# A change to a kernel

A Trainium2 kernel in raw Bass. Each change is traced through the code before it is run; then its result is given, and at the end why.

## The inputs

The reference program's inputs, by name, type and shape:

~~~text
x: float32 [625, 1024]
src: int32 [10625]
dst: int32 [10625]
edge_type_8: int32 [10625]
edge_weight: float32 [10625]
L0_gnn_W: float32 [1024, 1024]
L0_mix_Wq: float32 [1024, 1024]
L0_mix_Wk: float32 [1024, 1024]
L0_mix_Wv: float32 [1024, 1024]
L0_mix_proj: float32 [1024, 256]
L0_ffn_router_w: float32 [1024, 16]
L0_ffn_router_b: float32 [16]
L0_ffn_w_gate: float32 [16, 1024, 1408]
L0_ffn_w_up: float32 [16, 1024, 1408]
L0_ffn_w_down: float32 [16, 1408, 1024]
L0_ffn_sw_gate: float32 [1024, 1408]
L0_ffn_sw_up: float32 [1024, 1408]
L0_ffn_sw_down: float32 [1408, 1024]
L1_gnn_weight: float32 [8, 1024, 1024]
L1_gnn_root: float32 [1024, 1024]
L1_gnn_bias: float32 [1024]
L1_gnn_w_gate: float32 [2048, 1024]
L1_gnn_b_gate: float32 [1024]
L1_mix_Wqkv: float32 [1024, 3072]
L1_mix_bqkv: float32 [3072]
L1_mix_Wout: float32 [1024, 1024]
L1_mix_bout: float32 [1024]
L1_mix_omega: float32 [64, 256]
L1_ffn_w_router: float32 [1024, 8]
L1_ffn_w1: float32 [8, 1024, 64]
L1_ffn_w3: float32 [8, 1024, 64]
L1_ffn_w2: float32 [8, 64, 1024]
L1_ffn_ws1: float32 [1024, 64]
L1_ffn_ws3: float32 [1024, 64]
L1_ffn_ws2: float32 [64, 1024]
~~~

## The kernel

This version passes the check below. Parts that the changes do not touch are left out, as marked.

~~~python
import concourse.bass as bass
from concourse import mybir
ALU = mybir.AluOpType
ACT = mybir.ActivationFunctionType
F32 = mybir.dt.float32
F32R = mybir.dt.float32r
BF16 = mybir.dt.bfloat16
I32 = mybir.dt.int32
U32 = mybir.dt.uint32
U16 = mybir.dt.uint16
I16 = mybir.dt.int16
AX = mybir.AxisListType.X
N, D, T, TP = 625, 1024, 5, 125
# ... lines 14 to 16 left out
NG, GC = 32, 3
NW = NG * GC
NCB = NW // 2
NR, NH, NS = 6, 3, 6
# ... lines 21 to 33 left out
        self.name, self.sem, self.step, self.n, self.at = name, nc.alloc_semaphore(name), step, 0, {}
    def up(self, *keys):
        self.n += self.step
        for k in keys:
            self.at[k] = self.n
        return self.sem, self.step
# ... lines 40 to 50 left out
    def wait_ge(self, sig, *key):
        v = sig.n if not key else sig.at.get(key[0], 0) if self.counting else sig.at[key[0]]
        if v > self.had.get(sig.name, 0):
            self.e.wait_ge(sig.sem, v)
            self.had[sig.name] = v
class Banks:
    def __init__(self, nc):
        self.ps = nc.alloc_psum_tensor("ps", [128, 8, 512], F32)
# ... lines 59 to 61 left out
        self.next, self.held, self.group, self.need, self.outs = 0, set(), {}, {}, {}
# ... lines 63 to 65 left out
        for key, got in self.group.items():
# ... lines 67 to 71 left out
    def take(self, key, n=1, wide=1):
        got, at = [], self.next
# ... lines 74 to 87 left out
        self.group[key] = got
        return got
    def before(self, key, i=None):
        return self.need[key][i] if i is not None else [x for y in self.need[key] for x in y]
    def out(self, key, i=0, tag=None):
        self.outs.setdefault((key, i), []).append(tag)
        return self.emptied[self.group[key][i]].sem, 1
    def done(self, key, i=0, tag=None):
        return self.emptied[self.group[key][i]], (key, i, tag)
    def empty(self, key, i=0):
        return self.emptied[self.group[key][i]], ("all", key, i)
    def one(self, b, rows=128, a=0, n=512):
        return self.ps[0:rows, b, a:a + n]
# ... lines 101 to 106 left out
class Chunk:
    def __init__(self, key, src, n, region, keep=None, pool=False, raw=None, part=0, with_it=()):
        self.key, self.src, self.n, self.region, self.keep, self.pool, self.raw = key, src, n, region, keep, pool, raw
        self.part, self.with_it = part, with_it
class Weights:
# ... lines 112 to 116 left out
    def add_two(self, keys, src, n, region):
        self.add(keys[0], src, n, region, with_it=keys[1:])
        self.add(keys[1], src, n, region, part=1)
    def place_loads(self, raws, highs):
        mine = [c for c in self.all if c.region == 1]
        last_in, held, load = {}, {}, -1
        for i, c in enumerate(mine):
            if not c.part:
# ... lines 125 to 132 left out
            at = slice(c.part * c.n, (c.part + 1) * c.n)
# ... lines 134 to 154 left out
    def due(self, key, done, ahead=None):
# ... lines 156 to 161 left out
class Memory:
# ... lines 163 to 165 left out
    def at(self, name, off, n, dt=F32):
        assert off % 32 == 0 and off + n * (2 if dt in (BF16, U16, I16) else 4) <= self.size, (name, off, n)
        return self.nc.alloc_sbuf_tensor_at(name, [128, n], dt, offset=self.base + off)[:, :]
def mm(e, out, l, r, start, stop):
    return e.matmul(out, l, r, start=start, stop=stop, skip_group_check=True)
def mm3(e, outs, L, Rs, start, stop):
    k = len(outs)
    for part, (l, rp) in enumerate(((L[0], 0), (L[0], 1), (L[1], 0))):
        for i in range(k):
            ins = mm(e, outs[i], l, Rs[i][rp], start and part == 0, stop and part == 2)
    return ins
def mm_high(e, outs, L, highs, start):
    for l, first in ((L[0], start), (L[1], False)):
        for out, r in zip(outs, highs):
            mm(e, out, l, r, first, False)
def mm_low(e, outs, l, lows, stop):
    for out, r in zip(outs, lows):
        ins = mm(e, out, l, r, False, stop)
    return ins
def tt(e, out, x, y, op):
    return e.tensor_tensor(out, x, y, op)
# ... lines 187 to 196 left out
class Program:
    def __init__(self, nc, a, out):
# ... lines 199 to 208 left out
        self.ps = Banks(nc)
# ... lines 210 to 217 left out
        self.ident, self.iota = m["cst"][:, 0:128], m["cst"][:, 128:128 + NT]
# ... lines 219 to 221 left out
    def memory(self, nc):
# ... lines 223 to 232 left out
        def at(name, off, n, dt=F32):
            m[name] = M.at(name, off, n, dt)
        def pair(name, off, n):
            at(name + "_h", off, n, F32R)
            at(name + "_l", off + (n * 4 + 31) // 32 * 32, n, F32R)
        R1, R2, R3, U, W = self.oR1, self.oR2, self.oR3, self.oU, self.oW
# ... lines 239 to 284 left out
            pair(n, R1 + 20480 + i * 8000, 4 * S2)
            at(n, R1 + 20480 + i * 8000 + 4000, 4 * S2)
        pair("s5", R1 + 36480, 4 * TP)
        at("s5", R1 + 38496, 4 * TP)
        for i, n in enumerate(("s3", "s4")):
            pair(n, R3 + 16384 + i * 8000, 4 * S2)
            at(n, R3 + 16384 + i * 8000 + 4000, 4 * S2)
        places = {("B11", 0): W + 16384, ("B11", 1): W + 20480, ("T1", 0): W + 24576, ("T1", 1): W, ("T2", 0): W + 4096, ("T2", 1): W + 8192,
                  ("T4", 0): W + 12288, ("B12", 0): R3, ("B12", 1): R3 + 4096, ("B22", 0): R3 + 8192, ("B22", 1): U, ("B21", 0): U + 4096,
                  ("B21", 1): U + 8192, ("T4", 1): U + 12288}
        for (n, j), o in places.items():
            at(f"{n}_{j}", o, 1024)
            at(f"{n}_{j}_l", o, 1024, F32R)
        for j in range(2):
            at(f"T3_{j}", places["B12", j], 1024)
            at(f"T3_{j}_l", places["B12", j], 1024, F32R)
        at("vrow", U + 4096, 1024)
        at("bh0", R3 + 32384, 1024, F32R)
        at("bh2", U + 16384, 1024, F32R)
        at("csel0", R3, NCB * 128, BF16)
        at("csel1", U, NCB * 128, BF16)
        at("ohr", R3 + 12288, NW * 8, BF16)
        at("seb", R3 + 13824, NW * 4)
        at("gdst", R3 + 15360, NW, I32)
        at("ct", R3 + 36864, NW * 8)
        at("inv", R1 + 40512, T * 8)
        at("wrow", R3 + 36864, NW * 8)
# ... lines 312 to 319 stand in the diff
        pair("xe1", R3 + 6272, KD * C0)
        pair("heT", R3 + 12544, FB * C0)
        at("eg", R3 + 21184, F0)
        at("sg", R3 + 32448, NT)
        at("hf", R3 + 34976, NT)
        at("rlt0", R3, NT)
        at("eo", U, 1024)
        pair("hid", U + 4096, 2 * NT)
        at("hid2_h", R1 + 37888, NT, F32R)
        at("hid2_l", R3 + 37504, NT, F32R)
        for i in range(7):
            at(f"yg{i}", R3 + i * 4096 if i < 6 else R1, 1024)
        for i, n in enumerate(("zk", "zq")):
            pair(n, U + i * 10048, 2 * NT)
        pair("kp0", R3, 1280)
        pair("qp0", R3 + 10240, 1256)
        pair("va", R3 + 20320, 1280)
        pair("kw0", R3 + 30560, 256)
        at("et0", R3 + 32608, 1280)
        at("rt", R3 + 37728, 640)
        at("oT", R1, 8 * NT)
        at("vf", R1 + 17600, 640)
        pair("kp1", R1 + 20160, 1280)
        pair("qp1", R1 + 30400, 1256)
        for k in range(KD):
            o = (R1 + 20096 if k < 4 else R3) + (k % 4) * 5056
            at(f"oh{k}", o, NT, F32R)
# ... lines 347 to 353 left out
        pair("cwT", R3 + 25152, NT)
        at("sel", R3 + 30208, NF1 * 128, F32R)
        at("cwa", U, T * 128)
        at("sa", U + 2560, NT)
        for i in range(3):
            at(f"ga{i}", U + (5120, 10240, 12800)[i], NT)
        at("rlt1", U + 15360, NT)
        at("self", U + 7680, NF1 * 128)
        o = [self.oS]
        def small(name, n, dt=F32):
            at(name, o[0], n, dt)
            o[0] += (n * (2 if dt == BF16 else 4) + 31) // 32 * 32
        def spair(name, n):
            small(name + "_h", n, F32R)
            small(name + "_l", n, F32R)
        small("cst", 128 + NT)
        at("tri", R2 + 27232, 128)
        S0 = o[0]
        small("zrow", 128)
        small("ones", 128, F32R)
        small("trib", 128, BF16)
        small("oneb", 128, BF16)
        at("gh2", o[0], D, F32R)
        spair("om", 512)
        for i in range(NR):
            at(f"gr{i}", rows_at[2 + i], D)
            at(f"gl{i}", rows_at[2 + i], D, F32R)
# ... lines 381 to 388 stand in the diff
        at("se", B, NW * 4)
        pair("sw", B + 1984, NW)
        at("off", B + 2752, NG, I32)
        at("n32", B + 2880, T, I32)
        at("widx", B + 3040, EC, I32)
        at("idx", B + 3392, EC, I32)
        at("dat2", B + 3744, EC * 4)
        S1 = o[0]
        for n in ("srcf", "dstf", "typf", "w", "bk", "blk"):
            small(n, EC)
        small("dat", EC * 4)
        small("gblk", NG)
        small("goff", NG, I32)
        at("ei", R2 + 27776, 3 * EC, I32)
        for n in ("kvf0", "kvf1"):
            at(n, S1, 256)
            S1 += 1024
        at("cs", S1 - 2048, NW * 8)
        at("kw1_h", S0, 256, F32R)
        at("kw1_l", S1, 256, F32R)
        assert S1 + 1024 <= o[0]
        small("bcol", 7 * 8)
        small("st", T * 12)
        small("mv", T * 2)
        small("r0", T)
        small("r1", T)
        small("r2", T)
        small("nrm", T)
        small("shift", T)
        for i, (n, dt) in enumerate((("gidx", I32), ("gtl", F32), ("gw", F32))):
# ... lines 419 to 426 left out
        for n in ("vs", "sl", "pos", "wi", "sd", "sg_", "sdp"):
# ... lines 428 to 433 left out
    def s(self, name):
        if name not in self.sigs:
            self.sigs[name] = Sig(self.nc, name)
        return self.sigs[name]
# ... lines 438 to 442 left out
    def weights(self):
# ... lines 444 to 506 left out
        for h in range(2):
            for part in (1, 0):
                for i in range(4):
                    if (h, part, i) == (1, 0, 3):
                        W.add(("zgate", h, part, i), a["gate"][part, h, i], 1024, 3, keep=(m["zgp_h"], m["zgp_l"]))
                    else:
                        W.add(("zgate", h, part, i), a["gate"][part, h, i], 1024, 3)
# ... lines 514 to 602 left out
    def sync(self, e):
# ... lines 604 to 611 left out
        for c in self.W.all:
# ... lines 613 to 630 left out
            if c.part:
# ... lines 632 to 663 left out
    def a_high(self, q, key, ahead=None):
# ... lines 665 to 669 left out
    def a_place(self, q, c):
        if c.over:
            q.wait_ge(self.s("product"), c.over.key)
        elif c.key in (("rw1", 0), ("zgate", 1, 0, 3)):
            q.wait_ge(self.s("x_with"), ("bg", T - 1))
        elif c.key == ("w1", 0):
            q.wait_ge(self.s("summed"), (NW - 1, 1))
# ... lines 677 to 685 left out
    def v_low(self, q, key, ahead=None):
# ... lines 687 to 709 left out
    def t_first(self, q, L, keys):
        outs = {key: self.t_pair(q, key) for key in keys}
        for i in range(2):
            q.wait_ge(*self.ps.done(("ln", L, (2, T - 1)[i]), 1, "low"))
            both, _ = self.t_chunk(q, keys[0])
            for k in range(KD):
                for j in range(2):
                    ins = mm(q.e, outs[keys[0]][i], both[:, k * 128:(k + 1) * 128], self.Tk(k)[i][j], k == 0 and j == 0, k == KD - 1 and j == 1)
# ... lines 718 to 728 left out
    def t_trn(self, q, key, name="T"):
# ... lines 730 to 736 left out
        group = (name, *more, h)
# ... lines 738 to 748 left out
        group = (name, *more, h)
# ... lines 750 to 776 left out
        self.ps.held = set()
# ... lines 778 to 782 left out
    def v_add_x(self, q, group, h, stats=None):
# ... lines 784 to 807 left out
        self.ps.held = set(self.ps.take("Wk", 4))
# ... lines 809 to 815 left out
        self.ps.held = set()
    def t_feature(self, q, n, o):
        e, m, ps = q.e, self.m, self.ps
# ... lines 819 to 830 left out
    def t_count(self, q, name, nb, scan):
        e, m, ps = q.e, self.m, self.ps
# ... lines 833 to 838 left out
        mm(e, ps.one(b, TP, 0, nb), m["trib"][0:TP, 0:TP], tot, True, True)
        mm(e, ps.one(b, TP, 64, nb), m["oneb"][0:TP, 0:TP], tot, True, True).then_inc(*self.s("sort_sums").up(name))
# ... lines 841 to 874 left out
    def v_features(self, q):
# ... lines 876 to 894 left out
        stt(e, dat[:, :, 0], blk, -float(TP), srcf, ALU.mult, ALU.add)
# ... lines 896 to 907 left out
        end, base = self.v_ends(q, "weighted", T, 128 * GC, "wssc")
# ... lines 909 to 921 left out
        self.v_groups(q, end, m["o2"][0:1, 0:NG], m["off"][0:1, :], NT, "off")
    def v_buckets(self, q, nb, bucket, soh):
        q.wait_ge(self.s("sorted"))
        tt(q.e, self.m[soh][0:TP, :].rearrange("p (b c) -> p b c", b=nb), self.iota[0:TP, 0:nb].unsqueeze(2).to_broadcast([TP, nb, EC]),
           bucket.unsqueeze(1).to_broadcast([TP, nb, EC]), ALU.is_equal).then_inc(*self.s("sorted").up())
    def v_rank(self, q, name, a, b, soh, ssc):
        c = slice(a * EC, b * EC)
        q.wait_ge(self.s("sorted"))
        q.e.tensor_tensor_scan(self.m[ssc][0:TP, c], self.m["oneb"][0:TP, 0:1].to_broadcast([TP, (b - a) * EC]), self.m[soh][0:TP, c],
                               0.0, ALU.mult, ALU.add).then_inc(*self.s("sorted").up((name, "scan")))
    def v_ends(self, q, name, nb, size, scan):
        e, m, ps, S = q.e, self.m, self.ps, self.s("sorted")
        nch, end, base, n32, one, had = (m[n][0:TP, i:i + nb] for n, i in (("lg", 0), ("lg", nb), ("pr", 0), ("n32", 0), ("o1", 0), ("o2", 0)))
        group = ("counts", name)
        b = ps.group[group][0]
        before, total = ps.one(b, TP, 0, nb), ps.one(b, TP, 64, nb)
# ... lines 938 to 950 left out
        ts(e, nch, nch, 1.0, 1.0 / size, ALU.max, ALU.mult).then_inc(*S.up())
# ... lines 952 to 956 left out
        e.tensor_tensor_scan(end, one, nch, 0.0, ALU.mult, ALU.add).then_inc(*S.up())
# ... lines 958 to 960 left out
        ts(e, nch, nch, float(size), -1.0, ALU.mult, ALU.add).then_inc(*S.up())
# ... lines 962 to 964 left out
    def v_groups(self, q, end, at, off, unit, key):
        e, S = q.e, self.s("sorted")
        iota = self.iota[0:at.shape[0], 0:NG]
        end = end[0:at.shape[0], :]
        q.wait_ge(S)
        ts(e, at, iota, end[:, 0:1], None, ALU.is_ge).then_inc(*S.up())
        for b in range(1, T - 1):
            q.wait_ge(S)
            stt(e, at, iota, end[:, b:b + 1], at, ALU.is_ge, ALU.add).then_inc(*S.up())
        q.wait_ge(S)
        ts(e, off, at[0:1, :], float(unit), None, ALU.mult).then_inc(*S.up(key))
    def v_placed(self, q, name, a, b, base):
# ... lines 977 to 981 left out
        tt(e, st, of(ssc), base[:, a:b].unsqueeze(2).to_broadcast([TP, b - a, EC]), ALU.add).then_inc(*S.up())
        q.wait_ge(S)
        tt(e, st, st, of(soh), ALU.mult).then_inc(*S.up())
# ... lines 985 to 988 left out
    def v_index(self, q, pos, tmp, nch, idx, key):
# ... lines 990 to 992 left out
        ts(e, idx, pos, 1.0 / 128, 1.0 / 256 - 0.5, ALU.mult, ALU.add).then_inc(*S.up())
# ... lines 994 to 996 left out
        stt(e, pos, tmp, -128.0, pos, ALU.mult, ALU.add).then_inc(*S.up())
        q.wait_ge(S)
        stt(e, pos, pos, float(nch), tmp, ALU.mult, ALU.add).then_inc(*S.up())
        q.wait_ge(S)
        e.tensor_copy(idx, pos).then_inc(*S.up(key))
    def v_sort(self, q, step):
# ... lines 1003 to 1015 left out
        if step == 2:
            stt(e, dat[:, :, 0], typf, float(N), srcf, ALU.mult, ALU.add).then_inc(*S.up())
            stt(e, dat[:, :, 1], blk, -float(TP), dstf, ALU.mult, ALU.add).then_inc(*S.up())
            e.tensor_copy(dat[:, :, 2], dstf).then_inc(*S.up())
            e.tensor_copy(dat[:, :, 3], typf).then_inc(*S.up("dat2"))
        if step == 3:
            self.ends = self.v_ends(q, "related", T, 128 * GC, "ssc")
# ... lines 1023 to 1030 left out
    def p_sort(self, q):
# ... lines 1032 to 1040 left out
        for c in range(EC):
            if c == 30:
                e.dma_start(self.d_edges.rearrange("(p c) f -> p (c f)", p=128), m["none"]).then_inc(*self.landed("no_edges").up(1))
            to = bass.IndirectOffsetOnAxis(ap=m["widx"][0:TP, c:c + 1].bitcast(U32), axis=0)
            e.indirect_dma_start(self.d_wedges, to, m["dat"][0:TP, 4 * c:4 * c + 4], None).then_inc(*self.landed("weighted_edges").up(c))
# ... lines 1046 to 1048 left out
    def p_scatter(self, q, part):
        q.wait_ge(self.s("sorted"), "goff")
        for c in range(part * 10, min(part * 10 + 10, EC)):
            to = bass.IndirectOffsetOnAxis(ap=self.m["idx"][0:TP, c:c + 1].bitcast(U32), axis=0)
            q.e.indirect_dma_start(self.d_edges, to, self.m["dat2"][0:TP, 4 * c:4 * c + 4], None).then_inc(*self.landed("edges").up(c))
# ... lines 1054 to 1067 left out
        e, ps = q.e, self.ps
        buf, _ = self.layernorm_of(L)
        key = ("ln", L, t)
# ... lines 1071 to 1085 left out
    def a_normalize(self, q, L, t):
        m = self.m
        q.wait_ge(self.s("deviation"), (L, "shift", 3 if L and t > 2 else 0))
        q.e.activation(self.layernorm_of(L)[0][t], rows(self.x, T)[:, t, :], ACT.Identity, bias=m["shift"][0:TP, t:t + 1],
                       scale=m["nrm"][0:TP, t:t + 1]).then_inc(*self.s("normalized").up((L, t)))
# ... lines 1091 to 1116 left out
        ps = self.ps
# ... lines 1118 to 1127 left out
    def v_deviation(self, q, L, a, b):
# ... lines 1129 to 1134 left out
        tt(e, r1, r2, r2, ALU.mult).then_inc(*S.up())
        q.wait_ge(S)
        tt(e, r1, r1, r0, ALU.mult).then_inc(*S.up())
        q.wait_ge(S)
        ts(e, r1, r1, -0.5, 1.5, ALU.mult, ALU.add).then_inc(*S.up())
        q.wait_ge(S)
        tt(e, rs, r2, r1, ALU.mult).then_inc(*S.up())
        q.wait_ge(S)
        stt(e, shift, m["mv"][0:TP, 2 * a:2 * b:2], -1.0, rs, ALU.mult, ALU.mult).then_inc(*S.up((L, "shift", a)))
# ... lines 1144 to 1148 left out
        key = ("ln", L, t)
# ... lines 1150 to 1171 left out
    def v_layernorm(self, q, L):
# ... lines 1173 to 1178 left out
        ts(q.e, self.layernorm_of(L)[0][3], rows(self.x, T)[:, 3, :], self.m["mv"][0:TP, 6:7], self.m["nrm"][0:TP, 3:4],
           ALU.subtract, ALU.mult).then_inc(*self.s("normalized_by_vector").up((L, 3)))
# ... lines 1181 to 1190 left out
        m, ps = self.m, self.ps
# ... lines 1192 to 1202 left out
    def t_mix0(self, q):
        e, m, ps = q.e, self.m, self.ps
# ... lines 1205 to 1255 left out
        for t in range(T):
            for c in range(2):
                L = self.Tt(c, t, "qf")
                for j in range(2):
                    ins = mm(e, ps.one(b, TP, t * 100, 100), L[j], m["ones"][:, 0:100], c == 0 and j == 0, c == 1 and j == 1)
        ins.then_inc(*S.up("zs"))
    def t_num(self, q, h, t):
        m, ps = self.m, self.ps
        key = ("num", h, t)
# ... lines 1265 to 1276 left out
        group, h, _, x0, x1, hi, _ = piece
# ... lines 1278 to 1283 left out
        group, h, _, x0, x1, hi, _ = piece
        q.wait_ge(*self.ps.done(group, 0, h))
        q.e.activation(hi, x1, ACT.Copy).then_inc(*self.s("elu_high").up((*group, h)))
    def a_mix0(self, q):
        e, m, ps = q.e, self.m, self.ps
# ... lines 1289 to 1313 left out
        e.dma_start(self.ei[0:E0 * C0, :].rearrange("(p r) (c d) -> p (r c) d", p=112, d=128),
                    m["zrow"][0:112, :].unsqueeze(1).to_broadcast([112, 112, 128])).then_inc(*self.landed("no_tokens").up(0))
# ... lines 1316 to 1326 left out
        group, h, src, x0, x1, hi, lo = piece
        key = (*group, h)
# ... lines 1329 to 1337 left out
        e, ps = q.e, self.ps
        group, h, src, x0, x1, hi, lo = piece
        key = (*group, h)
# ... lines 1341 to 1346 left out
        e, m, ps = q.e, self.m, self.ps
# ... lines 1348 to 1394 left out
    def v_num(self, q, h, t):
        c = slice(t * D + h * 512, t * D + (h + 1) * 512)
        key = ("num", h, t)
        q.wait_ge(self.s("mix0_sums"), key)
        q.wait_ge(self.s("over_sum"), 0)
        stt(q.e, self.x[:, c], self.ps.one(self.ps.group[key][0], TP), self.m["nrm"][0:TP, t:t + 1], self.x[:, c], ALU.mult, ALU.add).then_inc(*self.ps.out(key))
        self.xd = self.ps.done(key)
    def t_adjacency(self, q):
        e, m, ps = q.e, self.m, self.ps
        for g in range(NG):
            outs = self.t_pair(q, ("weight", g))
            for c in range(g * GC, (g + 1) * GC):
                od = m[f"od{c % 14}"]
                q.wait_ge(self.s("targets"), c)
                for j, n in enumerate(("lh", "ll")):
                    q.wait_ge(self.s("sources_weighted"), (("high", "low")[j], c))
                    for h in range(2):
                        ins = mm(e, outs[h][0:TP], m[f"{n}{c % 4}"][:, 0:TP], od[:, h * H:(h + 1) * H], c == g * GC and j == 0, c == g * GC + GC - 1 and j == 1)
# ... lines 1413 to 1417 left out
    def a_adjacency(self, q):
        e, m, ps = q.e, self.m, self.ps
        for c in range(NW):
# ... lines 1421 to 1427 left out
            e.activation(lh, lc, ACT.Copy, scale=m["sw_h"][:, c:c + 1].bitcast(F32)).then_inc(*self.s("sources_weighted").up(("high", c)))
            e.activation(ll, lc, ACT.Copy, scale=m["sw_l"][:, c:c + 1].bitcast(F32)).then_inc(*self.s("sources_weighted").up(("low", c)))
    def v_targets(self, q, c):
# ... lines 1431 to 1435 left out
        ts(q.e, self.m[f"od{c % 14}"], self.iota, self.m["se"][:, 4 * c + 1:4 * c + 2], None, ALU.is_equal).then_inc(*self.s("targets").up(c))
    def v_adjacency(self, q):
        e, m, ps, regs = q.e, self.m, self.ps, self.regs
        for g in range(NG):
            if g % 2 and g < 4 * T - 4:
                self.v_num(q, g // 2 // T, g // 2 % T)
            for c in range(g * GC + 14, min(g * GC + 17, NW)):
                self.v_targets(q, c)
            if g % 8 == 0:
                q.wait_ge(self.s("sorted"), "off")
                e.reg_load(regs, m["off"][0:1, g:g + 8])
            q.wait_ge(self.s("chunk"), g * GC + GC - 1)
# ... lines 1448 to 1454 left out
    def p_adjacency(self, q):
# ... lines 1456 to 1459 left out
        for c in range(NW):
# ... lines 1461 to 1464 left out
            e.tensor_scalar(m[f"lc{c % 12}"], self.iota[:, 0:128], se[:, c, 0:1], None, ALU.is_equal).then_inc(*self.s("sources").up(c))
# ... lines 1466 to 1468 left out
        e, m, ps = q.e, self.m, self.ps
# ... lines 1470 to 1490 left out
        e, m, ps = q.e, self.m, self.ps
# ... lines 1492 to 1516 left out
    def t_route(self, q, R, step):
        e, m, ps = q.e, self.m, self.ps
        if step == 0:
# ... lines 1520 to 1522 left out
            for i, t in ((0, 2), (1, T - 1)):
                q.wait_ge(*ps.done(("ln", (1, 3)[R], t), 1, "low"))
                for k in range(KD):
                    for j in range(2):
                        ins = mm(e, outs[i], both[:, k * 128:(k + 1) * 128], self.Tk(k)[i][j], k == 0 and j == 0, k == KD - 1 and j == 1)
# ... lines 1528 to 1536 left out
        if step == 5 and R == 0:
# ... lines 1538 to 1541 left out
            for t in range(T):
                for u in range(t + 1):
                    l = m["trib"][0:TP, 0:TP] if u == t else m["oneb"][0:TP, 0:TP]
                    ins = mm(e, ps.one(b, TP, t * 16, 16), l, m["cb"][0:TP, u * 16:(u + 1) * 16], u == 0, u == t)
# ... lines 1546 to 1569 left out
    def v_route(self, q, R, step):
        e, m, ps, S = q.e, self.m, self.ps, self.s("routed")
# ... lines 1572 to 1574 left out
        wide = lambda z: z.unsqueeze(2).to_broadcast([TP, T, ne])
# ... lines 1576 to 1597 left out
        if step == 3:
# ... lines 1599 to 1603 left out
            tt(e, pr, pr, wide(m5), ALU.mult).then_inc(*S.up())
# ... lines 1605 to 1610 left out
        if step == 4:
# ... lines 1612 to 1614 left out
            iot = self.iota[0:TP, 0:ne].unsqueeze(1).to_broadcast([TP, T, ne])
            for k, n in enumerate(("o1", "o2")):
                o = m[n][0:TP, 0:T * ne].rearrange("p (t e) -> p t e", t=T)
                tt(e, o, iot, i8f[:, :, k:k + 1].to_broadcast([TP, T, ne]), ALU.is_equal).then_inc(*S.up((R, "best")))
# ... lines 1619 to 1626 left out
    def v_chosen(self, q):
# ... lines 1628 to 1637 left out
        tt(e, v2, v8[:, :, 0:2], m5.unsqueeze(2).to_broadcast([TP, T, 2]), ALU.mult).then_inc(*S.up())
        tt(e, m["cb"][0:TP, :], m["o1"][0:TP, :], m["o2"][0:TP, :], ALU.add).then_inc(*S.up((0, "chosen")))
    def v_places(self, q, step):
        e, m, ps, S = q.e, self.m, self.ps, self.s("routed")
        pf, wi, sd, sg, sdp = (m[n][0:TP, :] for n in ("pos", "wi", "sd", "sg_", "sdp"))
        r3 = lambda z: z.rearrange("p (t k) -> p t k", t=T)
        if step == 6:
            q1, pos = m["q1"][0:TP, :], r3(pf)
            q.wait_ge(self.s("place_sums"), 0)
            for k, n in enumerate(("o1", "o2")):
                q.wait_ge(S)
                tt(e, q1, ps.one(ps.group["places"][0], TP, 0, 80), m[n][0:TP, :], ALU.mult).then_inc(*ps.out("places", 0, k))
                q.wait_ge(*ps.done("places", 0, k))
                e.tensor_reduce(pos[:, :, k], q1.rearrange("p (t e) -> p t e", t=T), AX, ALU.add).then_inc(*S.up())
        if step == 7:
# ... lines 1653 to 1655 left out
            stt(e, r3(sg), i8k, float(C0), r3(pf), ALU.mult, ALU.add)
            ts(e, sdp, self.iota[0:TP, 0:2 * T], float(TP), m["bcol"][0:TP, 33:34], ALU.mult, ALU.add).then_inc(*S.up())
# ... lines 1658 to 1660 left out
            tt(e, sd, sg, sdp, ALU.subtract).then_inc(*S.up())
            q.wait_ge(S)
            tt(e, sd, sd, wi, ALU.mult).then_inc(*S.up())
            q.wait_ge(S)
            tt(e, sd, sd, sdp, ALU.add).then_inc(*S.up())
            q.wait_ge(S)
            e.tensor_copy(m["sdi"][0:TP, :], sd).then_inc(*S.up("to"))
            ts(e, pf, pf, float(C0 - 1), None, ALU.min).then_inc(*S.up())
            q.wait_ge(S)
            stt(e, r3(sg), i8k, float(C0), r3(pf), ALU.mult, ALU.add).then_inc(*S.up())
            q.wait_ge(S)
            e.tensor_copy(m["sgi"][0:TP, :], sg).then_inc(*S.up("from"))
            tt(e, m["vs"][0:TP, :], m["vs"][0:TP, :], wi, ALU.mult).then_inc(*S.up("share"))
# ... lines 1674 to 1695 left out
        e, m, ps = q.e, self.m, self.ps
# ... lines 1697 to 1712 left out
    def v_unit(self, q, i):
        e, m, ps = q.e, self.m, self.ps
# ... lines 1715 to 1717 left out
        elif kind == "up":
# ... lines 1719 to 1724 left out
            tt(e, two(m["hf"]), ps.two(ps.group["swu", z][0]), two(m["sg"]), ALU.mult).then_inc(*ps.out(("swu", z)))
# ... lines 1726 to 1768 left out
        ps, xin = self.ps, self.m["xin"]
# ... lines 1770 to 1777 left out
        ps = self.ps
        ps.held = set(ps.group["wg", x]) if n == "wu" else set()
        bs = ps.take((n, x), 3)
        ps.held = set()
# ... lines 1782 to 1797 left out
        ps = self.ps
# ... lines 1799 to 1807 left out
        ps = self.ps
        ps.held = set(ps.group["wu", x + 1]) if x < E0 - 1 else set()
        bs = ps.take(("down", x), 2)
        ps.held = set()
# ... lines 1812 to 1826 left out
    def a_experts(self, q):
        e, m, ps = q.e, self.m, self.ps
# ... lines 1829 to 1875 left out
        for i in range(6, 2 * T):
            y = m[f"yg{i % 7}"][0:TP, :]
            q.wait_ge(self.landed(f"gathered{i % 7}"), i)
            e.activation(y, y, ACT.Copy, scale=m["vs"][0:TP, i:i + 1]).then_inc(*self.s("gathered_weighted").up(i))
# ... lines 1880 to 1919 left out
        e, m, ps = q.e, self.m, self.ps
# ... lines 1921 to 1974 left out
    def v_product(self, q, x, i):
        m, ps = self.m, self.ps
# ... lines 1977 to 1979 left out
        tt(q.e, m["eg"][0:C0, a:b], ps.one(ps.group["wu", x][i], C0, 0, b - a), m["eg"][0:C0, a:b], ALU.mult).then_inc(*ps.out(("wu", x), i))
    def v_combine(self, q, t):
        m = self.m
        c = slice(t * D, (t + 1) * D)
        for k in range(2):
# ... lines 1985 to 1988 left out
            stt(q.e, self.x[:, c], m[f"yg{i % 7}"][0:TP, :], m["vs"][0:TP, i:i + 1], self.x[:, c], ALU.mult, ALU.add).then_inc(*self.s("combined").up(i))
            self.xd = self.s("combined"), i
    def p_experts(self, q):
        e, m = q.e, self.m
        q.wait_ge(self.s("routed"), "to")
        q.wait_ge(self.landed("no_tokens"), 0)
        for i in range(2 * T):
            q.wait_ge(*self.normalized(1, i // 2))
            to = bass.IndirectOffsetOnAxis(ap=m["sdi"][0:TP, i:i + 1].bitcast(U32), axis=0)
            e.indirect_dma_start(self.ei[:, :], to, m["xn"][0:TP, (i // 2) * D:(i // 2 + 1) * D], None).then_inc(*self.landed("placed").up(i))
# ... lines 1999 to 2013 left out
            of = bass.IndirectOffsetOnAxis(ap=m["sgi"][0:TP, i:i + 1].bitcast(U32), axis=0)
            e.indirect_dma_start(m[f"yg{i % 7}"][0:TP, :], None, self.eo[:, :], of).then_inc(*self.landed(f"gathered{i % 7}").up(i))
        q.wait_ge(*self.ps.done(("swd", FB - 5, 1), T - 1))
        for i in range(6, 2 * T):
            x = self.x[:, i // 2 * D:(i // 2 + 1) * D]
            q.wait_ge(self.s("gathered_weighted"), i)
            if i % 2:
                q.wait_ge(self.s("combined_by_gpsimd"), i - 1)
            tt(e, x, x, m[f"yg{i % 7}"][0:TP, :], ALU.add).then_inc(*self.s("combined_by_gpsimd").up(i))
    def p_keep(self, q):
        for t in range(T):
            q.wait_ge(*self.normalized(2, t))
            for f, g in shares(TP):
                q.e.dma_start(self.d_xn[f:g, t * D:(t + 1) * D], self.m[f"lnx{t}"][f:g, :]).then_inc(*self.landed("kept_rows").up(t))
    def om(self, s, a, b):
        return tuple(self.m["om_" + j][:, s * 256 + a:s * 256 + b] for j in "hl")
    def blocks(self):
        keys = [(n, h, i) for n in ("root", "Wout") for h in range(2) for i in range(4)] + [("zgate", 0, 1, i) for i in range(4)]
        return [(b, key, 10 * b) for b, key in enumerate(keys)]
    def t_sum(self, q, slot):
        m, ps = self.m, self.ps
        if slot not in self.summed_at:
            return
        c = self.summed_at[slot]
        g, j = c // GC, c % GC
        key = ("sum", g)
        if j == 0:
# ... lines 2041 to 2069 stand in the diff
        else:
            q.wait_ge(self.s("summed"), (c - NH, 1))
# ... lines 2072 to 2077 stand in the diff
        m, ps = self.m, self.ps
        if g % 8 == 0:
            q.wait_ge(self.s("sorted"), "goff")
            q.e.reg_load(self.regs, m["goff"][0:1, g:g + 8])
        v = q.e.snap(self.regs[g % 8], min_val=0, max_val=(T - 1) * D)
        for h in range(2):
            u = m["ua"][0:TP, h * 512:(T - 1) * D + h * 512 + 512][:, bass.ds(v, 512)]
            q.wait_ge(self.s("summed"), (g * GC + GC - 1, h))
            q.wait_ge(*self.ud)
            tt(q.e, u, ps.one(ps.group["sum", g][h], TP), u, ALU.add).then_inc(*ps.out(("sum", g), h))
            self.ud = ps.done(("sum", g), h)
    def p_rows(self, q):
        e, m = q.e, self.m
        for t in range(T):
            q.wait_ge(self.landed(f"y_{t}"), 7)
        q.wait_ge(self.s("feature_low"), ("q", 7, 1))
        for f, g in shares(TP):
            e.dma_start(m["row"][f:g, :], self.a["brow"][2, f:g, :]).then_inc(*self.landed("row").up("gate"))
        q.wait_ge(self.s("attention_sums"), ("out", 7, 0))
        for c in range(NW):
            if c >= NR:
                q.wait_ge(self.s("summed"), (c - NR, 1))
            elif c > 1:
                q.wait_ge(self.s("out_low"), 7)
            of = bass.IndirectOffsetOnAxis(ap=m["gidx"][:, c:c + 1].bitcast(U32), axis=0)
            e.indirect_dma_start(m[f"gr{c % NR}"], None, self.d_y[:, :], of).then_inc(*self.landed(f"rows{c % NR}").up(c))
        q.wait_ge(self.s("product"), ("Wout", 1, 3))
        for t in range(T):
# ... lines 2106 to 2120 left out
        ps = self.ps
# ... lines 2122 to 2134 left out
        for j, key in ((0, ("rel", 0, 1, 2)), (1, ("rel", 0, 1, 3))):
# ... lines 2136 to 2169 left out
        e, m, ps = q.e, self.m, self.ps
# ... lines 2171 to 2193 left out
        ps = self.ps
        self.slot_banks = [1, 2, 3, 4, 5]
        ps.held, ps.next = {0, 6, 7}, 1
        ps.take(("root", 0), T)
        ps.held, ps.next = set(self.slot_banks), 6
# ... lines 2199 to 2201 left out
        ps.next = 0
        self.t_turn_values(q, 7, 0)
        self.t_root(q, 0, (1,))
        ps.next = 0
        self.t_turn_values(q, 7, 1)
        ps.next = 6
        self.t_attend(q, 7, 0)
        self.t_root(q, 1, (0,))
        ps.next = 6
# ... lines 2211 to 2213 left out
        ps = self.ps
# ... lines 2215 to 2228 left out
        m, ps = self.m, self.ps
# ... lines 2230 to 2237 left out
        m, ps = self.m, self.ps
        key = ("k", p, s)
# ... lines 2240 to 2248 left out
        m, ps = self.m, self.ps
        key = ("q", p, s)
# ... lines 2251 to 2258 left out
    def t_values(self, q, p, s):
        m, ps = self.m, self.ps
        key = ("kv", p, s)
# ... lines 2262 to 2264 left out
        q.wait_ge(self.s("feature_low"), ("k", p, s))
# ... lines 2266 to 2273 left out
        ps = self.ps
        key = ("kw", p, s)
# ... lines 2276 to 2282 left out
    def t_attend(self, q, p, s):
        m, ps = self.m, self.ps
        key = ("out", p, s)
        outs = self.t_pair(q, key)
        q.wait_ge(*ps.done(("kw", p, s), 0, "low"))
        q.wait_ge(self.s("feature_low"), ("q", p, s))
# ... lines 2289 to 2294 left out
        ps = self.ps
# ... lines 2296 to 2303 left out
    def a_feature(self, q, kind, p, s):
        e, m, ps = q.e, self.m, self.ps
        dst, cut, et = self.feature_of(kind, p, s)
        q.wait_ge(self.s("attention_sums"), (kind, p, s))
        q.wait_ge(self.s("z_low") if s == 0 else self.s("feature_low"), ("z" + kind, p, 1) if s == 0 else (kind, p, 0))
# ... lines 2309 to 2314 left out
    def v_feature(self, q, kind, p, s):
        m, ps = self.m, self.ps
# ... lines 2317 to 2321 left out
        lo_of(q.e, cut(m[dst + "_l"], c), cut(et, c), cut(m[dst + "_h"], c)).then_inc(*self.s("feature_low").up((kind, p, s)))
    def a_z(self, q, nm, p):
        e, m, ps = q.e, self.m, self.ps
        col = (8 if nm == "zk" else 0) + p
        bias = m["bcol"][:, col:col + 1]
        zf = m["et0" if nm == "zk" else "et1"][:, 0:2 * NT].rearrange("p (s i n) -> p s i n", s=2, i=2)
        A, B = slice(0, 64), slice(64, 128)
# ... lines 2329 to 2331 left out
        if p:
            q.wait_ge(self.s("feature_low"), (nm[1], p - 1, 1))
        else:
            q.wait_ge(self.landed("kept_rows"), T - 1)
            q.wait_ge(self.s("x_with"), "bout")
            q.wait_ge(self.s("row_weights"), 0)
        e.activation(zf[A, 0], ps.two(b, A), ACT.Identity, bias=bias[A]).then_inc(*ps.out(("qkv", col), 0, 0))
        e.activation(zf[B, 0], ps.two(b, A), ACT.Square, bias=bias[A]).then_inc(*ps.out(("qkv", col), 0, 1))
        e.activation(zf[B, 1], ps.two(b, B), ACT.Identity, bias=bias[B]).then_inc(*ps.out(("qkv", col), 0, 2))
        e.activation(zf[A, 1], ps.two(b, B), ACT.Square, bias=bias[B]).then_inc(*ps.out(("qkv", col), 0, 3))
    def v_z(self, q, nm, p):
        e, m, ps = q.e, self.m, self.ps
# ... lines 2344 to 2355 left out
        e, m, ps = q.e, self.m, self.ps
# ... lines 2357 to 2415 left out
    def a_part(self, q, k):
        q.wait_ge(self.s("attended"), k)
# ... lines 2418 to 2439 left out
    def v_out(self, q, p, s):
# ... lines 2441 to 2443 left out
        if p:
            q.wait_ge(self.s("attended"), p - 1)
        ts(q.e, rt[num], self.ps.two(self.ps.group["out", p, s][0], den), 1e-6, None, ALU.add).then_inc(*self.ps.out(("out", p, s), 0, "den"))
    def v_over(self, q, p):
        m, ps = self.m, self.ps
# ... lines 2449 to 2454 left out
        tt(q.e, o, o, rt, ALU.mult).then_inc(*self.s("attended").up(p))
    def v_attention(self, q):
        e, m, ps = q.e, self.m, self.ps
# ... lines 2458 to 2512 left out
        self.ps.next = 6
    def part(self, kh, t):
# ... lines 2515 to 2518 left out
    def jobs(self, n):
        two_of = lambda g, lhs, start, tag=None: [(g, i, lhs(i), start, tag) for i in range(2)]
        return {"B11": two_of("Y", lambda i: self.part(0, i), True) + [("V", 0, self.part(0, 4), True, None)],
                "T1": two_of("Z", lambda i: self.mixed("s1", i), True),
                "T2": two_of("Y", lambda i: self.mixed("s2", i), False, "p1"),
                "B21": two_of("X", lambda i: self.part(1, i), True) + [("V", 0, self.part(1, 4), False, None)],
                "T3": two_of("Y", lambda i: self.mixed("s3", i), False, "u2") + [("V", 1, self.part(0, 4), True, None)],
                "B22": two_of("Z", lambda i: self.mixed("s4", i), False, "c22") + [("V", 1, self.mixed("s5", 0, TP), False, None)],
                "T4": two_of("Y", lambda i: self.part(1, i + 2), False, "u3")}[n]
# ... lines 2528 to 2534 left out
        ps = self.ps
# ... lines 2536 to 2566 left out
    def t_counts(self, q):
        m, ps = self.m, self.ps
# ... lines 2569 to 2571 left out
        for c in range(NW):
            q.wait_ge(self.s("count_targets"), c // (NCB // 2))
            i, j = c // NCB, c % NCB
            ins = mm(q.e, ps.one(bs[i], 128, j * 8, 8), m[f"csel{i}"][:, j * 128:(j + 1) * 128], m["ohr"][:, c * 8:(c + 1) * 8], True, True)
# ... lines 2576 to 2606 left out
    def a_block_high(self, q, r, s):
        n, j = STEPS[s]
        hi, src, _ = self.block(r, s)
        if n[0] == "B":
# ... lines 2611 to 2623 left out
    def v_block_mixed(self, q, r, n, j):
# ... lines 2625 to 2633 left out
        for z in (x, y):
            if z[0] == "B":
# ... lines 2636 to 2647 left out
        ps = self.ps
# ... lines 2649 to 2659 left out
        ps = self.ps
        for g, n, tag, step, at, (h, t) in ((("V", 0, None, 9, 2, (0, 4)), ("V", 1, None, 11, 2, (1, 4)), ("Y", 0, "c21", 13, 0, (0, 2)), ("Y", 1, "c21", 13, 1, (0, 3))) if r == 8 else ()):
# ... lines 2662 to 2680 left out
    def v_relations(self, q):
# ... lines 2682 to 2708 left out
                        self.v_add(q, 2 * t + 1)
        for j in range(2):
            self.v_block_mixed(q, 1, "T1", j)
            self.v_block_low(q, 1, j)
        self.v_mixed(q, 1)
        self.v_last(q)
        self.v_mixed(q, 2)
        for j in range(2):
            self.v_block_mixed(q, 1, "T2", j)
        for r in range(1, 9):
            for s in range(NSTEP):
                if s + 2 < NSTEP:
                    self.v_block_low(q, r, s + 2)
                elif r < 8:
                    self.v_block_low(q, r + 1, s + 2 - NSTEP)
                elif s == NSTEP - 2:
                    self.v_low(q, ("qkv", 8), 1)
                self.v_block_leaves(q, r, s)
                if s < 2:
                    self.v_block_mixed(q, r, "T4", s)
                if s == 0:
                    for j in range(2):
                        self.v_block_mixed(q, r, "T3", j)
                if r == 1 and s in (1, 3, 4):
                    self.v_mixed(q, {1: 3, 3: 4, 4: 5}[s])
                if r == 1 and s > 4 and s % 2:
                    self.v_counts(q, (s - 5) // 2)
# ... lines 2736 to 2743 stand in the diff
        S = self.s("edge_columns")
        if step == 0:
            q.wait_ge(self.landed("edges_again"), 0)
            ts(e, m["gidx"], seb[:, :, 0], 0.0, None, ALU.max).then_inc(*S.up())
            ts(e, m["gdst"], seb[:, :, 2], 0.0, None, ALU.max).then_inc(*S.up("indices"))
            e.tensor_copy(m["gtl"], seb[:, :, 1]).then_inc(*S.up("targets"))
            tt(e, m["ohr"].rearrange("p (c r) -> p c r", r=8), self.iota[:, 0:8].unsqueeze(1).to_broadcast([128, NW, 8]),
               seb[:, :, 3].unsqueeze(2).to_broadcast([128, NW, 8]), ALU.is_equal).then_inc(*S.up("relations"))
            q.wait_ge(S, "targets")
        n = NCB // 2
        a = step % 2 * n
        tt(e, m[f"csel{step // 2}"].rearrange("p (c n) -> p c n", c=NCB)[:, a:a + n, :], self.iota[:, 0:128].unsqueeze(1).to_broadcast([128, n, 128]),
           m["gtl"][:, step * n:(step + 1) * n].unsqueeze(2).to_broadcast([128, n, 128]), ALU.is_equal).then_inc(*self.s("count_targets").up(step))
    def v_counted(self, q):
        ps = self.ps
        q.wait_ge(self.s("counted"), 0)
        for i in range(2):
            q.e.tensor_copy(self.m["cs"][0:TP, i * NCB * 8:(i + 1) * NCB * 8], ps.one(ps.group["cnt"][i], TP, 0, NCB * 8)).then_inc(*ps.out("cnt", i))
    def v_counts(self, q, t):
        e, m, ps = q.e, self.m, self.ps
        S = self.s("counts")
        cs, ct, inv = m["cs"][0:TP, :], m["ct"][0:TP, :], m["inv"][0:TP, :]
        for i in range(2):
            q.wait_ge(*ps.done("cnt", i))
        by = lambda z: z.rearrange("p (g k) -> p g k", g=NG)
        q.wait_ge(S)
        stt(e, by(ct), m["gblk"][0:TP, :].unsqueeze(2).to_broadcast([TP, NG, GC * 8]), float(t), by(cs), ALU.is_equal, ALU.mult).then_inc(*S.up())
# ... lines 2771 to 2777 left out
    def v_weights(self, q):
        e, m = q.e, self.m
        by = lambda n: m[n].rearrange("p (c r) -> p c r", r=8)
        q.wait_ge(self.landed("row_weights"), NW - 1)
        tt(e, by("wrow"), by("wrow"), by("ohr"), ALU.mult).then_inc(*self.s("row_weights").up())
        q.wait_ge(self.s("row_weights"))
        e.tensor_reduce(m["gw"], by("wrow"), AX, ALU.add).then_inc(*self.s("row_weights").up(0))
    def p_relations(self, q):
# ... lines 2786 to 2793 left out
        for c in range(NW):
# ... lines 2795 to 2797 left out
            e.indirect_dma_start(m["wrow"][:, c * 8:(c + 1) * 8], None, self.d_inv[:, :], of).then_inc(*self.landed("row_weights").up(c))
# ... lines 2799 to 2829 left out
        for b, key, slot in self.blocks():
# ... lines 2831 to 2842 left out
    def v_window(self, q):
        ps = self.ps
        ahead = 2
        self.ud = self.landed("bias_of_u"), 0
        for b, key, slot in self.blocks():
            for i in range(10):
# ... lines 2849 to 2854 left out
                if c is not None and c % GC == GC - 1:
                    self.v_sum(q, c // GC)
# ... lines 2857 to 2874 left out
    def t_gate(self, q):
        ps = self.ps
        for h in range(2):
# ... lines 2878 to 2882 left out
            for part in (1, 0):
                for i in range(4):
                    if h and not part and i > 1:
# ... lines 2886 to 2888 left out
                    key = ("zgate", h, part, i)
                    hi, lo = self.t_chunk(q, key)
                    first, last = part == 1 and i == 0, part == 0 and i == 3
                    for at, (j, t) in enumerate([(j, t) for j in range(2) for t in range(T)] if not last else [(j, t) for t in range(T) for j in range(2)]):
# ... lines 2893 to 2896 left out
                        if not part and not h:
# ... lines 2898 to 2900 left out
                        ins = mm3(q.e, [ps.one(bs[t], TP)], self.Tt(k, t, "T" if part else "uT"), [(hi[:, c], lo[:, c])], first and j == 0, last and j == 1)
# ... lines 2902 to 2905 left out
                        if not h and part:
# ... lines 2907 to 2920 left out
        ps = self.ps
        key = ("turned_u", t)
# ... lines 2923 to 2936 left out
    def a_turned_u(self, q, t):
        u = self.m["ua"][0:TP, t * D:(t + 1) * D]
        q.wait_ge(self.s("turned_u"), t)
        q.wait_ge(self.s("summed"), (NW - 1, 1))
# ... lines 2941 to 2945 left out
        e, m, ps = q.e, self.m, self.ps
# ... lines 2947 to 2958 left out
    def a_gate(self, q):
        for h in range(2):
            for part in (1, 0):
                for i in range(4):
                    self.a_high(q, ("zgate", h, part, i))
                    if (h, part, i) == (0, 0, 0):
                        self.a_turned_u(q, 4)
        self.a_high(q, ("rw1", 0))
    def v_gate(self, q):
        e, m, ps = q.e, self.m, self.ps
        for h in range(2):
            for part in (1, 0):
                for i in range(4):
                    self.v_low(q, ("zgate", h, part, i))
                    if (h, part, i) == (0, 0, 0):
                        self.v_turned_u(q, 4)
            for t in range(T):
# ... lines 2976 to 2982 left out
                tt(e, z, ps.one(ps.group["z", h][t], TP), z, ALU.mult).then_inc(*ps.out(("z", h), t))
# ... lines 2984 to 2994 left out
    def p_gate(self, q):
# ... lines 2996 to 2998 left out
        for t in range(T):
# ... lines 3000 to 3002 left out
            tt(e, tb, m["ua"][0:TP, t * D:(t + 1) * D], m["row"][0:TP, :], ALU.mult).then_inc(*self.s("bias_times").up(t))
# ... lines 3004 to 3028 left out
    def t_weigh(self, q, j):
# ... lines 3030 to 3034 left out
        for i in range(2):
            for jj, n in enumerate(("cwT_h", "cwT_l")):
                ins = mm(q.e, outs[i], m["sel"][:, j * 128:(j + 1) * 128], m[n][:, i * H:(i + 1) * H], jj == 0, jj == 1)
        ins.then_inc(*self.s("cwj").up(j))
    def a_ffn(self, q):
        e, m, ps = q.e, self.m, self.ps
        self.a_route(q, 1, 0)
        for j in range(NF1):
# ... lines 3043 to 3056 left out
            to, of = (slice(0, 128),) * 2 if j < NF1 - 1 else (slice(64, 128), slice(0, 64))
            e.activation(two(m["sa"][to]), ps.two(ps.group[self.first(j)][0], of), ACT.Silu).then_inc(*ps.out(self.first(j), 0, "gate"))
# ... lines 3059 to 3067 left out
    def v_ffn(self, q):
        e, m, ps = q.e, self.m, self.ps
        self.v_route(q, 1, 0)
        for j in range(NF1):
# ... lines 3072 to 3091 left out
            tt(e, g, ps.two(ps.group[self.second(j)][0], p), two(m["sa"][p]), ALU.mult).then_inc(*ps.out(self.second(j), 0, "times"))
            if j == NF1 - 1:
                self.v_low(q, ("w2", 0, 0))
            for i in self.weighed(j):
# ... lines 3096 to 3100 left out
                tt(e, two(g), ps.two(ps.group["cwj", i][0], p), two(g), ALU.mult).then_inc(*ps.out(("cwj", i)))
# ... lines 3102 to 3107 left out
    def v_weighted(self, q):
# ... lines 3109 to 3118 left out
        stt(e, cwa[:, :, 0:8], pr, 2.0 / 3.0, o1, ALU.mult, ALU.mult).then_inc(*S.up((1, "cwa")))
# ... lines 3120 to 3189 left out
~~~

## The check

Each version is built for the chip and then run in the instruction-level simulator with its race detector on. The run must end, and the outputs must be finite and agree with the reference within bounds. A version can fail by a data race, a semaphore race, a deadlock, NaN or inf, wrong values, a read of memory that it has not written, or a refusal by the build. The simulator fills memory that was never written with NaN and refuses most reads of bytes that still belong to an earlier tile. The race detector takes semaphore waits and drains, with what follows from them, as order. Queue order serves between TensorE's matmuls and transposes, except in the row-tile case below; on another engine it does not order a compute instruction's write after an earlier compute instruction's read, whatever the distance. It also counts as data races, when nothing orders them, two engines on one PSUM bank and 32-partition quadrant, reads included; two matmuls from different row tiles of one tiling mode into one bank and quadrant; and two Pool instructions in which different Q7 cores both read or both write the same 16 partitions, the cores being counted from each operand's start partition. A wait on an engine's compute instruction covers its earlier compute instructions. Most reads of SBUF or PSUM bytes last written under another tensor's name are refused, padding included.

## Change 1, to the kernel above

~~~diff
--- before.py
+++ after.py
@@ -312,8 +312,8 @@
         rows_at = [R3 + 20480, R3 + 24576] + [R3 + 28672, R3 + 32768] + [R1 + i * 4096 for i in range(4)]
         for i in range(2):
             at(f"gh{i}", rows_at[i], D, F32R)
-        for i in range(NS):
-            at(f"gs{i}", R3 + 36864 + i * 512, 128, F32R)
+        for i in range(2):
+            at(f"gs_of{i}", R3 + 36864 + i * GC * 512, GC * 128, F32R)
         at("xn", R3 + 2560, 5120)
         at("xin", R1, 1024)
         pair("xe0", R3, KD * C0)
@@ -381,8 +381,6 @@
         B = o[0]
         small("et1", 1280)
         at("row", B, 1024)
-        for i in range(2):
-            at(f"go{i}", B + 4096 + i * 512, 128)
         at("bh1", B, 1024, F32R)
         at("rwp", B, 1024, F32R)
         at("none", B, NW * 4)
@@ -2041,29 +2039,18 @@
             ps.next = self.sum_next
             ps.take(key, 2)
             self.sum_next = ps.next
-        q.wait_ge(self.s("row_targets"), c)
+        q.wait_ge(self.s("row_targets"), c // GC)
         q.wait_ge(self.s("rows_low"), c)
         for h in range(2):
             if j == 0:
                 for emptied in ps.before(key, h):
                     q.wait_ge(*emptied)
             for i, part in enumerate((m[f"gh{c % NH}"], m[f"gl{c % NR}"])):
-                ins = mm(q.e, ps.one(ps.group[key][h], TP), m[f"gs{c % NS}"][:, 0:TP], part[:, h * 512:(h + 1) * 512],
+                ins = mm(q.e, ps.one(ps.group[key][h], TP), m[f"gs_of{c // GC % 2}"][:, c % GC * 128:c % GC * 128 + TP], part[:, h * 512:(h + 1) * 512],
                          j == 0 and i == 0, j == GC - 1 and i == 1)
             ins.then_inc(*self.s("summed").up((c, h)))
     def a_rows(self, q, c):
         m = self.m
-        off, to = m[f"go{c % 2}"], m[f"gs{c % NS}"]
-        if c >= NS:
-            q.wait_ge(self.s("summed"), (c - NS, 1))
-        else:
-            q.wait_ge(self.s("feature_low"), ("q", 7, 1))
-            if c:
-                q.wait_ge(self.s("attended"), 7)
-        q.e.activation(off, self.iota[:, 0:128], ACT.Abs, bias=m["gtl"][:, c:c + 1]).then_inc(*self.s("row_offsets").up(c))
-        q.wait_ge(self.s("row_offsets"), c)
-        q.wait_ge(self.s("row_weights"), 1)
-        q.e.activation(to, off, ACT.Relu, bias=m["sd"][:, 0:1], scale=-1.0).then_inc(*self.s("row_targets").up(c))
         q.wait_ge(self.landed(f"rows{c % NR}"), c)
         if c < NH:
             q.wait_ge(self.s("attention_sums"), ("out", 7, 1))
@@ -2072,6 +2059,16 @@
         q.e.activation(m[f"gh{c % NH}"], m[f"gr{c % NR}"], ACT.Copy, scale=m["gw"][:, c:c + 1]).then_inc(*self.s("rows_high").up(c))
     def v_rows(self, q, c):
         m = self.m
+        if c % GC == 0:
+            g = c // GC
+            if g > 1:
+                q.wait_ge(self.s("summed"), (c - GC - 1, 1))
+            else:
+                q.wait_ge(self.s("attended"), 7)
+                q.wait_ge(self.s("feature_low"), ("q", 7, 1))
+                q.wait_ge(self.s("edge_columns"), "targets")
+            tt(q.e, m[f"gs_of{g % 2}"].rearrange("p (c n) -> p c n", c=GC), self.iota[:, 0:128].unsqueeze(1).to_broadcast([128, GC, 128]),
+               m["gtl"][:, c:c + GC].unsqueeze(2).to_broadcast([128, GC, 128]), ALU.is_equal).then_inc(*self.s("row_targets").up(g))
         q.wait_ge(self.s("rows_high"), c)
         stt(q.e, m[f"gl{c % NR}"], m[f"gr{c % NR}"], m["gw"][:, c:c + 1], m[f"gh{c % NH}"].bitcast(F32), ALU.mult, ALU.subtract).then_inc(*self.s("rows_low").up(c))
     def v_sum(self, q, g):
@@ -2736,8 +2733,6 @@
                 if s > 9 and r < 8:
                     self.v_block_mixed(q, r + 1, *(("T1", 0), ("T1", 1), ("T2", 0), ("T2", 1))[s - 10])
         self.v_weights(q)
-        q.e.memset(self.m["sd"][:, 0:1], 1.0).then_inc(*self.s("row_weights").up())
-        q.e.tensor_scalar(self.m["gtl"], self.m["gtl"], -1.0, None, ALU.mult).then_inc(*self.s("row_weights").up(1))
     def v_edges(self, q, step):
         e, m = q.e, self.m
         seb = m["seb"].rearrange("p (c f) -> p c f", f=4)
~~~

### Trace

1. The diff, hunk by hunk.
- Hunk 1: six float32r tiles `gs0..gs5` of 128 columns at `R3 + 36864` become two tiles `gs_of0`, `gs_of1` of 384 columns at the same base.
- Hunk 2: the scratch tiles `go0`, `go1` are removed.
- Hunk 3, `t_sum`: the wait on `row_targets` is keyed by `c // GC`; the stationary operand is a 125-column slice of `gs_of{g % 2}`.
- Hunk 3, `a_rows`: the Abs and Relu pair leaves ScalarE, with its waits on `summed`, `feature_low`, `attended`, `row_offsets`, `row_weights`.
- Hunk 4, `v_rows`: one VectorE `is_equal` per group writes `gs_of{g % 2}` and raises `row_targets` under key `g`.
- Hunk 5: the memset of `sd[:, 0:1]`, the negation of `gtl` and the `row_weights` key 1 are removed.

2. Space. Old: 6 × 512 = 3072 bytes from `R3 + 36864`. New: `gs_of0` covers 36864 to 38400, `gs_of1` 38400 to 39936, also 3072 bytes. The offset 1536 is a multiple of 32, so the assert in `Memory.at` holds. `NS` stays defined and has no printed use left.

3. Values. The old form was `relu(1 - |iota - gtl|)`, with `gtl` negated beforehand so that the bias subtracts. For whole numbers that is 1 where `iota == gtl` and 0 elsewhere. The new form compares `iota[:, 0:128]` with the un-negated `gtl[:, c:c + GC]`, and hunk 5 removes the negation to match. A padding value below zero matches no column in either form. `v_edges` read `gtl` before the negation, so it is unaffected. The shapes are [128, 3, 128] on all three operands. For c = 0, 1, 2 `t_sum` takes columns 0:125, 128:253, 256:381 of `gs_of0`; for c = 95, g = 31, `gs_of1` columns 256:381, built from `gtl[:, 93:96]`. All 384 columns are written under the new name before the read.

4. Is the operand legal? Both inputs are SBUF and start at partition 0, so the quadrant hang between Vector instructions is not in play. VectorE already writes a float32r tile by `is_equal` style work: `stt` into `gl`, and the broadcast form is that of the `csel` compare in `v_edges`. The partition still comes from dim 0, and the later dims step within the row.

5. Read after write on `gs_of`. `t_sum` waits `row_targets` at key `c // GC`, which is set by the compare of that group. Key g has value g + 1, one increment per group, all from VectorE, so the count is unambiguous.

6. Write after read on `gs_of`. Group g overwrites what group g − 2 read. The wait is `summed` at `(c - GC - 1, 1)`. For g = 2, c = 6, that is (2, 1), the last matmul of group 0. For g = 15, c = 45, it is (41, 1), the last chunk of group 13. For g = 31, c = 93, it is (89, 1), group 29. A wait on a TensorE instruction covers the earlier ones, so the reuse is closed.

7. Earlier owners of the bytes. `R3 + 36864` to 39936 overlaps, among others, `ct`, `wrow` (36864 to 39936), `et0` (32608 to 37728), `rt` (37728 to 40288) and `hid2_l`. For g = 0 and 1 the write waits `attended` 7, the last reader of `rt`, and `feature_low ("q", 7, 1)`. These are the waits of the old writer; the new code takes both even for the first write, which is stricter than the old c = 0 case. `wrow` is read last by `tensor_reduce(m["gw"], ...)`; `a_z` waits `row_weights` 0 before it writes `et0`, and `attended` 7 follows from that chain. These two VectorE waits are on VectorE's own increments; the order of calls in the left-out lines decides whether they precede `v_rows(0)`. `v_rows(0)` already waits `rows_high` 0, which follows `attention_sums ("out", 7, 1)`, and `v_window` is printed as a phase apart from `v_attention`, so attention work on VectorE comes first by the printed structure.

8. The read of `gtl`. It is written by `tensor_copy(m["gtl"], ...)` under key "targets", and the new code waits on `edge_columns` "targets". That closes the same-engine read after write, which, as the Trainium skill, VectorE: DVE Perf Modes, states, the DRAIN does not make safe.

9. Waits lost by ScalarE: `gw`. The old wait on `row_weights` 1 also covered `gw`, read as `scale=m["gw"][:, c:c + 1]`. `a_z` on ScalarE, for p = 0, waits `row_weights` 0, the increment on the reduce that writes `gw`. ScalarE reaches `a_rows` after that. VectorE reads `gw` after `rows_high`, which follows from it. `gw` remains ordered.

10. Waits lost by ScalarE: the first writes of `gh`. `gh0` is at `R3 + 20480` to 24576 and `gh1` at 24576 to 28672, inside `va` (20320 to 30560); `qp0_l` runs from 10240 + 5024 = 15264 to 20288 and ends below them. `gh2` aliases the pair `om`, 4096 bytes. For c < 3 the kept wait is `attention_sums ("out", 7, 1)`, the last attention matmul, which covers all earlier TensorE reads of `va` and `om`. Those matmuls waited on the writes to both. Does VectorE or ScalarE read these bytes later? The low part is formed from `va_h` by VectorE before the matmuls that wait on `values_low`. The lost `feature_low` and `attended` waits guard `et0` and `rt`, the bytes of `gs`, not those of `gh`. For c ≥ 3, `summed (c - NH, 1)` stays, and is later than the lost `(c - NS, 1)`.

11. Deadlock. `v_rows(6)` now waits `summed (2, 1)` first. It already waited `rows_high` 6, which ScalarE raises only after `summed (3, 1)`. The new wait `c − 4` is therefore weaker than one already implied, for every g > 1. TensorE waits `row_targets` g, issued just ahead of `rows_low` for c = 3g, which it already needed. No new cycle forms.

12. Removed names. `row_weights` key 1 had `a_rows` as its only printed waiter. `sd` is written by `v_places` before its reads there. The memset's removal drops a write and its increment of `row_weights`. `go` has no printed use left.

13. Neighbours on VectorE. The compare shares the reads of `iota` and `gtl` with others; the following `stt` touches `gl`, `gr`, `gw`, `gh`, none overlapping 36864 to 39936, as `gr1` ends at 32768 + 4096 = 36864.

14. Weighing. No fault is found in the printed lines. The riskiest new access is the VectorE overwrite of `gs_of{g % 2}` after TensorE's reads, closed by `q.wait_ge(self.s("summed"), (c - GC - 1, 1))`; next is the `gw` read on ScalarE, closed by the `row_weights` 0 wait in `a_z`. The version is expected to pass.

Verdict before the run: it passes the check (chance of passing: 82 in 100).

### Result

The version passed the check. It also gave the right result on a Trainium2 chip.

## Why change 1 passed

A near version read memory that it had not written, or went out of bounds:

~~~text
RuntimeError: Attempt to read data for sbuf tensor gs0_214 (id: 172) accessed memory that's potentially conflicting with
  - gs_of0_220 (line 168, 
~~~

From that version to this one:

~~~diff
--- before.py
+++ after.py
@@ -313,6 +313,4 @@
         for i in range(2):
             at(f"gh{i}", rows_at[i], D, F32R)
-        for i in range(NS):
-            at(f"gs{i}", R3 + 36864 + i * 512, 128, F32R)
         for i in range(2):
             at(f"gs_of{i}", R3 + 36864 + i * GC * 512, GC * 128, F32R)
@@ -384,6 +382,4 @@
         small("et1", 1280)
         at("row", B, 1024)
-        for i in range(2):
-            pass
         at("bh1", B, 1024, F32R)
         at("rwp", B, 1024, F32R)
@@ -2051,5 +2047,5 @@
                     q.wait_ge(*emptied)
             for i, part in enumerate((m[f"gh{c % NH}"], m[f"gl{c % NR}"])):
-                ins = mm(q.e, ps.one(ps.group[key][h], TP), m[f"gs{c % NS}"][:, 0:TP], part[:, h * 512:(h + 1) * 512],
+                ins = mm(q.e, ps.one(ps.group[key][h], TP), m[f"gs_of{c // GC % 2}"][:, c % GC * 128:c % GC * 128 + TP], part[:, h * 512:(h + 1) * 512],
                          j == 0 and i == 0, j == GC - 1 and i == 1)
             ins.then_inc(*self.s("summed").up((c, h)))
~~~

The change moves the one-hot matrices from six ScalarE-written tiles `gs0..gs5` to two VectorE-written tiles `gs_of0`, `gs_of1` on the same 3072 bytes, `R3 + 36864` to 39936. It breaks most easily where writer and reader disagree on the name. The line that keeps it right is the matmul operand in `t_sum`, `m[f"gs_of{c // GC % 2}"][:, c % GC * 128:c % GC * 128 + TP]`, which reads what `v_rows` wrote, after the wait on `row_targets` at key `c // GC`.

The near version kept both sets of tiles and still read `m[f"gs{c % NS}"][:, 0:TP]`. Its message names the pair: a read of `gs0_214` conflicting with `gs_of0_220`. The rule is the check's: most reads of bytes last written under another tensor's name are refused. In the code before the change, ScalarE's Relu wrote `gs{c % NS}` under that very name.

The addresses coincide: `gs{c % 6}` starts at (c % 6) × 512, and the new slice at (c // 3 % 2) × 1536 + (c % 3) × 512, the same byte. The near version would likely read the same data on a chip (not run).

Reuse rests on `summed (c - GC - 1, 1)`, the last matmul of group g − 2.

The trace in hindsight. The forecast was right. Step 3 decided it: `t_sum` reads slices of `gs_of{g % 2}`, and all 384 columns are written under that name first; steps 5 and 6 closed the order. Step 13 stands: `gr1` is `rows_at[3]`, at `R3 + 32768`, and ends at 36864, where `gs_of0` begins. Step 10 names the guarded bytes too narrowly: the lost wait on `feature_low ("q", 7, 1)` also guarded `et1`, on whose bytes the removed `go0` and `go1` lay (`B + 4096` to `B + 5120`); its conclusion about `gh` is not affected. Step 4 is false in calling the `stt` into `gl` "`is_equal` style work": that write is a multiply and subtract. The broadcast form in that step rested on analogy, since `csel` is BF16; the passed check settles that it is legal. Steps 7, 9, 10 and 12 rested on left-out call order or uses; the run found no race, deadlock or missing key there.

To carry over. When a buffer is re-declared under a new name or shape on the same bytes and its writer moves, check that every reader uses the new name and that its index maps to the slice just written, along with the key of its wait.
